# A change to a kernel

A Trainium2 kernel in raw Bass for eight cores. Each change is traced through the code before it is run; then its result is given, and at the end why.

## The inputs

From the reference program:

~~~python
kernel_name = 'mk_sandwich_d1_jaxref_1024_ee7b4f'
~~~

The reference program's inputs, by name, type and shape, before any split over the cores:

~~~text
L0_attn_x: float32 [8, 2048, 1024]
L0_attn_wq: float32 [1024, 1024]
L0_attn_wk: float32 [1024, 1024]
L0_attn_wv: float32 [1024, 1024]
L0_attn_wgq: float32 [1024, 512]
L0_attn_wgk: float32 [1024, 512]
L0_attn_wgv: float32 [1024, 512]
L0_attn_r_out_w: float32 [512, 1024]
L0_attn_gate_local_w: float32 [16, 64]
L0_attn_gate_remote_w: float32 [16, 64]
L0_attn_w_out: float32 [1024, 1024]
L0_ffn_packed_weight: int32 [262144]
L0_ffn_weight_scale: float32 [1]
L0_ffn_bias: float32 [1024]
~~~

## The kernel

This version passes the check below. Parts that the changes do not touch are left out, as marked.

~~~python
import contextlib
import numpy as np
import concourse.bass as bass
import concourse.mybir as mybir
from concourse.bass_utils import run_bass_kernel_spmd
from concourse.alu_op_type import AluOpType as OP
F32 = mybir.dt.float32
BF16 = mybir.dt.bfloat16
I32 = mybir.dt.int32
AF = mybir.ActivationFunctionType
AX = mybir.AxisListType.X
S = 2048
D = 1024
NT = 16
ND = 4
NSLOT = NT * ND
NEG = -1.0e30
MAGIC = 12582912.0
NUNIT = 24
def projection(i):
    return i if i < 8 else i + 4
class Count:
    def __init__(self, sem):
        self.sem = sem
        self.n = 0
    def inc(self, instr):
        self.n += 1
        instr.then_inc(self.sem, 1)
        return self.n
def build_program():
    nc = bass.Bass("TRN2", target_bir_lowering=False, detect_race_conditions=False)
    def hbm_in(name, shape, dt=F32):
        return nc.dram_tensor(name, shape, dt, kind="ExternalInput").ap()
# ... lines 34 to 51 left out
    y_h = nc.dram_tensor("y", [S, D], F32, kind="ExternalOutput").ap()
    def scratch(name, shape):
        return nc.dram_tensor(name, shape, F32, kind="Internal").ap()
# ... lines 55 to 61 left out
    sb = lambda name, shape, dt=F32: es.enter_context(nc.sbuf_tensor(name, shape, dt))
    sem = lambda name: es.enter_context(nc.semaphore(name))
    def generation(*tensors):
        with contextlib.ExitStack() as g:
            return [g.enter_context(nc.sbuf_tensor(*t)) for t in tensors]
    def region(name, size, *generations):
        out = [generation(*g) for g in generations]
        sb(name, [128, size])
        return out
    with es:
        ident = sb("identt", [128, 128])
# ... lines 73 to 80 left out
        col = lambda i, n=1: sm[:, i:i + n]
# ... lines 82 to 94 left out
        h_sum, (tern, Gp), (_, yo0, yo1, y1c, kT) = region(
            "RS", 8192,
            [(f"S{i}", [128, 4, 512], F32) for i in range(1, 5)],
            [("tern", [128, 8, 1024], BF16), ("Gp", [128, 4, 1024], F32)],
            [("ternk", [128, 4096], F32)] + [(f"yo{i}", [128, D], F32) for i in range(2)]
            + [("yone2", [128, D], F32), ("kT", [128, 8, 128], BF16)])
        yo = (yo0, yo1)
# ... lines 102 to 110 left out
        ao, y1 = ao_y1[0:2], (*ao_y1[2:4], y1c)
# ... lines 112 to 132 left out
        xs, mix, remg, z = (xs0, xs1), (mx0, mx1), (rm0, rm1), (z0, z1)
# ... lines 134 to 138 left out
        ppS = es.enter_context(nc.psum_tensor("ppS", [128, 4, 512], F32))
        psum = [ppS[:, i] for i in range(4)]
        psum += [es.enter_context(nc.psum_tensor(f"pp{i}", [128, 512], F32))[:] for i in range(4, 8)]
        c_st = 0
        c_mv = 48
        c_rs = 56
        c_nb = 60
        c_mx, c_sum = 64, 72
        c_l, c_r, c_nm = 80, 96, 112
        c_d, c_s, c_amax, c_t, c_fsc = 120, 121, 122, 123, 124
        ws_col, eps = col(126), col(127)
        low = col(88)
        unmagic = col(89)
        c_nb2 = 104
        d_id, d_small, d_gw = sem("d_id"), sem("d_small"), sem("d_gw")
        d_x = [sem(f"d_x{i}") for i in range(4)]
        d_wl = [sem(f"d_wl{i}") for i in range(2)]
        d_wr = [sem(f"d_wr{i}") for i in range(2)]
        d_vB = [sem(f"d_vB{i}") for i in range(4)]
        d_wg, d_wm, d_pk = sem("d_wg"), sem("d_wm"), sem("d_pk")
        d_gp = sem("d_gp")
        d_st = [sem(f"d_st{i}") for i in range(4)]
        d_gr = [sem(f"d_gr{i}") for i in range(2)]
# ... lines 162 to 168 left out
        d_y = [sem(f"d_y{i}") for i in range(2)]
# ... lines 170 to 173 left out
        p_sc, p_pt, p_pv, p_w = sem("p_sc"), sem("p_pt"), sem("p_pv"), sem("p_w")
        p_kT, p_f = sem("p_kT"), sem("p_f")
# ... lines 176 to 179 left out
        a_exp, a_pt, a_ao, a_rs2 = sem("a_exp"), sem("a_pt"), sem("a_ao"), sem("a_rs2")
        a_rs3, a_kT, a_rs4, a_n4 = sem("a_rs3"), sem("a_kT"), sem("a_rs4"), sem("a_n4")
        v_st1 = sem("v_st1")
        v_step, v_var1, v_h, v_pool, v_wg = (sem("v_step"), sem("v_var1"), sem("v_h"),
                                             sem("v_pool"), sem("v_wg"))
        v_eps, v_zero, v_wgc = sem("v_eps"), sem("v_zero"), sem("v_wgc")
        v_c11, v_c22, v_c12, v_s1, v_s3 = (sem("v_c11"), sem("v_c22"), sem("v_c12"), sem("v_s1"),
                                           sem("v_s3"))
        v_ls, v_lp, v_gr, v_rm = sem("v_ls"), sem("v_lp"), sem("v_gr"), sem("v_rm")
        v_nm, v_p2, v_r, v_mix = sem("v_nm"), sem("v_p2"), sem("v_r"), sem("v_mix")
        v_var2, v_y1, v_var3, v_k = sem("v_var2"), sem("v_y1"), sem("v_var3"), sem("v_k")
        v_z, v_var4, v_nb4 = sem("v_z"), sem("v_var4"), sem("v_nb4")
        g_sc, g_vd, g_y = sem("g_sc"), sem("g_vd"), sem("g_y")
        g_t, g_tv, g_s2, g_s4 = sem("g_t"), sem("g_tv"), sem("g_s2"), sem("g_s4")
        g_pk, g_tern, v_pk = sem("g_pk"), sem("g_tern"), sem("v_pk")
        def width(bk):
            return 64 * (bk + 1)
        def off(bk):
            return 32 if bk < 7 else 0
        def chunks(bk):
            return [min(128, width(bk) - 128 * c) for c in range((bk + 2) // 2)]
        def sync_program(E):
            def load_x(t):
                if t >= 4:
                    E.wait_ge(v_h, t - 3)
                E.dma_start(out=x_ring[t % 4][:], in_=x_h[128 * t:128 * (t + 1), :]
                            ).then_inc(d_x[t % 4], 16)
# ... lines 207 to 218 left out
            def load_vB(n, t):
                E.dma_start(out=t[:], in_=wv_h[n]).then_inc(d_vB[n], 16)
            load_x(0)
            E.dma_start(out=ident[:], in_=ident_h).then_inc(d_id, 16)
            load_w(0, 0)
            load_x(1)
# ... lines 225 to 271 left out
            def load_pk(i):
                if i:
                    E.wait_ge(v_pk, 4 * i)
                E.dma_start(out=pk0[:], in_=packed_h[:, 2 * i:2 * i + 2]).then_inc(d_pk, 16)
# ... lines 276 to 285 left out
            def load_k(T):
                E.dma_start(out=k_ring[T % 4][:], in_=k_d[T]).then_inc(d_k[T % 4], 16)
            def load_v(T):
                E.dma_start(out=v_ring[T % 4][:], in_=v_d[T]).then_inc(d_v[T % 4], 16)
            def load_q(T):
                E.dma_start(out=q_ring[T % 2][:], in_=q_d[T]).then_inc(d_q[T % 2], 16)
            def load_rem(T):
                E.dma_start(out=remg[T % 2][:], in_=rem_d[T]).then_inc(d_rm[T % 2], 16)
            def load_xs(T):
                E.dma_start(out=xs[T % 2][:], in_=x_h[128 * T:128 * (T + 1), :]
                            ).then_inc(d_xs[T % 2], 16)
            def store_rem(bk):
                for mp in range(4):
                    n = 4 * bk + mp
                    E.wait_ge(v_rm, n + 1)
                    E.dma_start(out=rem_d[2 * bk:2 * bk + 2, :, 256 * mp:256 * (mp + 1)
                                          ].rearrange("t p n -> p t n"),
                                in_=rst[n % 2][:]).then_inc(d_rs[n % 2], 16)
# ... lines 304 to 346 left out
            def store_y(f):
                E.wait_ge(g_y, f + 1)
                E.dma_start(out=y_h[128 * f:128 * (f + 1), :], in_=yo[f % 2][:]
                            ).then_inc(d_y[f % 2], 16)
            for T in range(2, NT):
                E.wait_ge(p_sc, 4 * ND * (T - 1))
                if T >= 3:
                    load_k(T)
                load_q(T)
                if T >= 3:
                    E.wait_ge(p_pv, ND * (T - 1))
                    if T >= 4:
                        E.wait_ge(g_vd, T - 3)
                    load_v(T)
                E.wait_ge(v_mix, 2 * (T - 1))
                load_rem(T)
                if T >= 3:
                    E.wait_ge(v_y1, T - 2)
                    load_xs(T - 1)
                if T >= 6:
                    store_y(T - 6)
            for f in range(NT - 6, NT):
                if f == NT - 6:
                    E.wait_ge(v_y1, NT - 2)
                    load_xs(NT - 1)
                store_y(f)
            for i in range(2):
                E.wait_ge(d_y[i], 16 * 8)
        def tensor_program(E):
            def transpose_h(t):
                E.wait_ge(v_h, t + 1)
                if t:
                    E.wait_ge(a_hT, 2 * t)
                for half in range(2):
                    for r in range(4):
                        c = 4 * half + r
                        i = E.matmul(psum[6 + half][:, 128 * r:128 * (r + 1)],
                                     h_tm[t % 2][:, 128 * c:128 * (c + 1)], ident[:],
                                     is_transpose=True, start=True, stop=True)
                    i.then_inc(p_hT, 1)
            def factors(u, p):
                P, r = divmod(u, 12)
                block = lambda tb, kh: hfm[:, 2 * P + tb, 4 * kh:4 * kh + 4]
                a = {1: block(0, 0), 2: block(0, 1), 3: h_sum[3], 4: block(1, 1), 5: h_sum[0], 6: h_sum[1],
                     7: h_sum[2]}[p]
                if r >= 8:
                    return a, {1: vB11, 2: vB21, 3: vB22, 4: v_sum[3], 5: v_sum[0], 6: v_sum[1],
                               7: v_sum[2]}[p]
                raw, total = w_raw[r % 2], w_sum[r % 2]
                return a, {1: raw[:, 0], 2: raw[:, 1], 3: raw[:, 3], 4: total[:, 3],
                           5: total[:, 0], 6: total[:, 1], 7: total[:, 2]}[p]
            def wait_weights(u, p):
# ... lines 399 to 412 left out
                else:
                    E.wait_ge(g_t, 4 * i + {5: 1, 6: 2, 7: 3, 4: 4}[p])
            def product(u, p, bank, start, done):
                wait_weights(u, p)
                a, b = factors(u, p)
# ... lines 418 to 428 left out
            def piece(u, p, bank, j, done):
                a, b = factors(u, p)
                cols = slice(128 * j, 128 * (j + 1))
                for k in range(4):
                    i = E.matmul(bank[:, cols], b[:, k], a[:, k, cols], start=(j == 0 and k == 0),
                                 stop=(j == 3 and k == 3), skip_group_check=True)
                if j == 3:
                    i.then_inc(done, 1)
            def bank_x(u):
                return psum[u % 2]
            def bank_y(u):
                return psum[2 + u % 2]
            def bank_z(u):
                return psum[3 if u == 1 else 4]
            def product_4(u):
                E.wait_ge(a_u3, u + 1)
                product(u, 4, bank_x(u), False, p_4)
            def product_3(u):
                E.wait_ge(v_c22, u + 1)
                product(u, 3, bank_y(u), False, p_3)
# ... lines 449 to 485 left out
            def latents():
                E.wait_ge(d_wg, 32)
                E.wait_ge(v_pool, 16)
                E.wait_ge(a_hT, 32)
                for bank, w in ((6, wgk_s), (7, wgv_s)):
                    for c in range(4):
                        for k in range(8):
                            i = E.matmul(psum[bank][:, 64 * c:64 * c + 64],
                                         w[:, k, 128 * c:128 * (c + 1)], pooled[:, k],
                                         start=(k == 0), stop=(k == 7))
                    i.then_inc(p_gkv, 1)
            def fold():
                E.wait_ge(d_wm, 32)
                E.wait_ge(a_gkv, 4)
                for ib in range(8):
                    if ib >= 2:
                        E.wait_ge(a_m, ib - 1)
                    for c in range(4):
                        i = E.matmul(psum[4 + ib % 2][:, 128 * c:128 * (c + 1)],
                                     wgqT_s[:, c, 128 * ib:128 * (ib + 1)], gkbd[:, c],
                                     start=True, stop=True)
                    i.then_inc(p_m, 1)
            def folded_values(c):
                for half in range(2):
                    n = 2 * c + half
                    if n == 0:
                        E.wait_ge(a_c21, NUNIT)
                        E.wait_ge(v_c12, NUNIT)
                    if n >= 3:
                        E.wait_ge(a_gp, n - 2)
                    E.matmul(psum[n % 3], gvbd[:, c], rout_s[:, c, 512 * half:512 * (half + 1)],
                             start=True, stop=True).then_inc(p_gp, 1)
# ... lines 518 to 606 left out
            def transpose_p(d, pair):
                t = d // ND
                E.wait_ge(g_sc, 2 * d + pair + 1)
                if d or pair:
                    E.wait_ge(a_pt, 2 * d + pair)
                else:
                    E.wait_ge(v_ls, NT)
                for hi in range(2):
                    for s in range(0 if t else 1, 2):
                        i = E.matmul(psum[4][:, 256 * hi + 128 * s:256 * hi + 128 * (s + 1)],
                                     Pb[d % 2][:, 2 * pair + hi, 128 * s:128 * (s + 1)], ident[:],
                                     is_transpose=True, start=True, stop=True)
                i.then_inc(p_pt, 1)
            def values(d):
                t, q = divmod(d, ND)
                E.wait_ge(a_pt, 2 * d + 2)
                if q == 0:
                    E.wait_ge(d_v[t % 4], 16 * (t // 4 + 1))
                    if t >= 2:
                        E.wait_ge(g_vd, t - 1)
                if d == 0:
                    E.wait_ge(a_lpT, NT)
                elif d % 2 == 0:
                    E.wait_ge(v_mix, d // 2)
                for pair in range(2):
                    p = 2 * q + pair
                    if t >= 2:
                        E.wait_ge(v_p2, 2 * (d - 2 * ND) + pair + 1)
                    for term in range(max(0, 1 - t), 3 if t >= 2 else 2):
                        for hi in range(2):
                            v = (v_ring[(t - 1) % 4], v_ring[(t - 2 if t >= 2 else t) % 4],
                                 v_diff[t % 2])[term]
                            probs = P2[pair][:, hi] if term == 2 else PT[pair][:, hi, term]
                            i = E.matmul(psum[5][64 * hi:64 * hi + 64,
                                                 128 * (p % 4):128 * (p % 4) + 128],
                                         v[:, 128 * p + 64 * hi:128 * p + 64 * hi + 64], probs,
                                         start=(term == max(0, 1 - t)),
                                         stop=(term == (2 if t >= 2 else 1)),
                                         tile_position=(0, 64 * hi))
                i.then_inc(p_pv, 1)
            def out_proj(w, half, *ks):
                for k in ks:
                    if k == 0:
                        E.wait_ge(v_mix, 2 * w + 1)
                        if w or half:
                            E.wait_ge(a_ao, 2 * w + half)
                        else:
                            E.wait_ge(d_wo, 32)
                            E.wait_ge(v_rm, 32)
                    if k == 4:
                        E.wait_ge(v_mix, 2 * w + 2)
                    wo = (wo_b if k >= 4 else wo_a)[:, k % 4, 512 * half:512 * (half + 1)]
                    i = E.matmul(psum[6], mix[w % 2][:, k], wo, start=(k == 0), stop=(k == 7))
                    if k == 7:
                        i.then_inc(p_w, 1)
            def transpose_k(e, half):
                if half:
                    E.wait_ge(a_kT, 2 * e + 1)
                else:
                    E.wait_ge(v_k, e + 1)
                    if e:
                        E.wait_ge(v_z, 2 * e)
                for r in range(4):
                    c = 4 * half + r
                    i = E.matmul(psum[7][:, 128 * r:128 * (r + 1)], u[:, 128 * c:128 * (c + 1)],
                                 ident[:], is_transpose=True, start=True, stop=True)
                i.then_inc(p_kT, 1)
            def ffn(f, half):
                E.wait_ge(a_kT, 2 * f + 2)
                if half:
                    E.wait_ge(v_z, 2 * f + 1)
                if f == 0 and half == 0:
                    E.wait_ge(g_tern, 16)
                for ic in range(8):
                    i = E.matmul(psum[7], kT[:, ic], tern[:, ic, 512 * half:512 * (half + 1)],
                                 start=(ic == 0), stop=(ic == 7))
                i.then_inc(p_f, 1)
            for d in range(ND * (NT + 3)):
                t, q = divmod(d, ND)
                w, e, f = t - 1, t - 2, t - 3
                dense, first, second = 0 <= w < NT, 0 <= e < NT, 0 <= f
                if d < NSLOT:
                    scores(d)
                lo = 4 * (q % 2)
                if dense:
                    out_proj(w, q // 2, lo)
                if 1 <= d <= NSLOT:
# ... lines 694 to 703 left out
                    out_proj(w, q // 2, lo + 3)
                if second and q == 0:
                    transpose_k(f, 1)
                if second and q in (1, 2):
                    ffn(f, q - 1)
                if first and q == 3:
                    transpose_k(e, 0)
                if 1 <= d <= NSLOT:
                    values(d - 1)
        def vector_program(E):
            step = Count(v_step)
            def chained(instr):
                E.wait_ge(v_step, step.inc(instr))
            def bn(c, src, half):
                return E.bn_stats(sm[:, c_st + 12 * c + 6 * half:c_st + 12 * c + 6 * half + 6],
                                  src[:, 512 * half:512 * (half + 1)])
            def aggregate(c):
                return E.bn_aggr(col(c_mv + 2 * c, 2), sm[:, c_st + 12 * c:c_st + 12 * c + 12])
            E.memset(eps, 1.0e-5).then_inc(v_eps, 1)
# ... lines 723 to 726 left out
            def statistics(t):
                xr = x_ring[t % 4]
                E.wait_ge(d_x[t % 4], 16 * (t // 4 + 1))
                if t:
                    E.wait_ge(v_var1, t)
                bn(0, xr, 0)
                bn(0, xr, 1).then_inc(v_st1, 1)
            def variance(t):
                E.wait_ge(v_st1, t + 1)
                if t:
                    E.wait_ge(a_rs1, t)
                aggregate(0).then_inc(v_var1, 1)
            def normalise(t):
                E.wait_ge(a_rs1, t + 1)
                chained(E.scalar_tensor_tensor(col(c_nb), col(c_mv), -1.0, col(c_rs), OP.mult,
                                               OP.mult))
                if t >= 2:
                    E.wait_ge(p_hT, 2 * (t - 1))
                E.tensor_scalar(h_tm[t % 2][:], x_ring[t % 4][:], col(c_rs), col(c_nb), OP.mult,
                                OP.add).then_inc(v_h, 1)
            def ln1(t):
                statistics(t)
                variance(t)
                normalise(t)
            def pool(t):
                E.wait_ge(a_hT, 2 * t + 2)
                j = t % 4
                E.reduce_sum(pooled[:, :, 4 * t:4 * t + 4],
                             hfm[:, t // 4, :, 128 * j:128 * (j + 1)].rearrange(
                                 "p k (s q) -> p k s q", q=32), axis=AX).then_inc(v_pool, 1)
# ... lines 757 to 790 left out
            def scale(u):
                return 0.125 if u % 12 < 4 else 1.0
            def block_11(u):
                E.wait_ge(p_2, u + 1)
                E.wait_ge(a_u1, u + 1)
                if u:
                    E.wait_ge(d_st[0], 16 * u)
                E.scalar_tensor_tensor(stage[0][:], psum[3 if u == 1 else 4], scale(u), U1[:],
                                       OP.mult, OP.add).then_inc(v_c11, 1)
            def block_22(u):
                E.wait_ge(p_5, u + 1)
                E.wait_ge(a_u3, u + 1)
                if u:
                    E.wait_ge(d_st[2], 16 * u)
                E.scalar_tensor_tensor(stage[2][:], psum[2 + u % 2], scale(u), U3[:],
                                       OP.mult, OP.add).then_inc(v_c22, 1)
            def block_12(u):
                E.wait_ge(p_3, u + 1)
                E.wait_ge(a_u2, u + 1)
                if u:
                    E.wait_ge(d_st[3], 16 * u)
                E.scalar_tensor_tensor(stage[3][:], psum[2 + u % 2], scale(u), U2[:],
                                       OP.mult, OP.add).then_inc(v_c12, 1)
# ... lines 814 to 845 left out
            def unpack(n):
                i, pos = divmod(n, 4)
                E.wait_ge(d_pk, 16 * (i + 1))
                if n:
                    E.wait_ge(g_pk, n)
                E.tensor_scalar(pk_t[:], pk0[:], 2 * pos, 3, OP.logical_shift_right, OP.bitwise_and
                                ).then_inc(v_pk, 1)
# ... lines 853 to 888 left out
            def gate_remote(bk, mp):
                n = 4 * bk + mp
                E.wait_ge(p_r, n + 1)
                if mp == 0:
                    E.wait_ge(d_grb[bk % 2], 32 * (bk // 2 + 1))
                if n >= 2:
                    E.wait_ge(d_rs[n % 2], 16 * (n // 2))
                E.tensor_tensor(rst[n % 2][:],
                                psum[6 + n % 2].rearrange("p (t n) -> p t n", t=2),
                                grb[bk % 2][:, :, 256 * mp:256 * (mp + 1)], OP.mult
                                ).then_inc(v_rm, 1)
# ... lines 900 to 920 left out
            def factor(d):
                t, q = divmod(d, ND)
                c = c_r + 4 * (d % 2)
                E.wait_ge(a_exp, 4 * d + 4)
                if d >= 2:
                    E.wait_ge(g_sc, 2 * d - 2)
                chained(E.reciprocal(col(c, 4), col(c_l + 4 * (d % 2), 4)))
                E.tensor_tensor(col(c, 4), col(c, 4), gl_s[:, t, 4 * q:4 * q + 4], OP.mult
                                ).then_inc(v_r, 1)
            def newest(d, pair):
                E.wait_ge(a_pt, 2 * d + pair + 1)
                E.wait_ge(p_pv, d)
                E.tensor_tensor(P2[pair][:], PT[pair][:, :, 1],
                                bass.AP(lower, 0, [[128, 128], [0, 2], [1, 128]]), OP.mult
                                ).then_inc(v_p2, 1)
            def mix_half(J):
                t, half = divmod(J, 2)
                E.wait_ge(p_pv, 2 * J + 2)
                if half == 0:
                    E.wait_ge(d_rm[t % 2], 16 * (t // 2 + 1))
                if t >= 2:
                    E.wait_ge(p_w, 2 * (t - 1))
                E.tensor_tensor(mix[t % 2][:, 4 * half:4 * half + 4].rearrange("p m n -> p (m n)"),
                                psum[5], remg[t % 2][:, 512 * half:512 * (half + 1)], OP.add
                                ).then_inc(v_mix, 1)
            def residual(e):
                E.wait_ge(a_rs2, e + 1)
                E.scalar_tensor_tensor(col(c_nb2 + e % 3), col(c_mv + 2), -1.0, col(c_rs + 1),
                                       OP.mult, OP.mult)
                if e >= 3:
                    E.wait_ge(g_y, e - 2)
                E.wait_ge(d_xs[e % 2], 16 * (e // 2 + 1))
                E.scalar_tensor_tensor(y1[e % 3][:], ao[e % 2][:], col(c_rs + 1), xs[e % 2][:],
                                       OP.mult, OP.add).then_inc(v_y1, 1)
            def centre(e):
                E.wait_ge(v_var3, e + 1)
                if e:
                    E.wait_ge(p_kT, 2 * e)
                chained(E.tensor_scalar(u[:], y1[e % 3][:], col(c_mv + 4), None, OP.subtract))
            def quantize(e):
                chained(E.reduce_max(col(c_amax), u[:], axis=AX, apply_absolute_value=True))
                E.wait_ge(a_rs3, e + 1)
                chained(E.tensor_scalar(col(c_d), col(c_amax), col(c_rs + 2), 1.0e-5, OP.mult,
                                        OP.max))
                chained(E.reciprocal(col(c_s), col(c_d)))
                chained(E.tensor_scalar(col(c_s), col(c_s), col(c_rs + 2), 127.0, OP.mult, OP.mult))
                E.tensor_scalar(u[:], u[:], col(c_s), MAGIC, OP.mult, OP.add).then_inc(v_k, 1)
                E.tensor_scalar(col(c_fsc + e % 2), col(c_d), ws_col, None, OP.mult)
            def ffn_out(f, half):
                hs = slice(512 * half, 512 * (half + 1))
                E.wait_ge(p_f, 2 * f + half + 1)
                if f >= 2:
                    E.wait_ge(a_n4, f - 1)
                E.scalar_tensor_tensor(z[f % 2][:, hs], psum[7], col(c_fsc + f % 2),
                                       bias_bc[:, hs], OP.mult, OP.add).then_inc(v_z, 1)
            for d in range(ND * (NT + 4)):
                t, q = divmod(d, ND)
                w, e, f, g = t - 1, t - 2, t - 3, t - 4
                dense, first, second, third = 0 <= w < NT, 0 <= e < NT, 0 <= f < NT, 0 <= g < NT
                if d % 2 and 3 <= d <= NSLOT + 1:
                    mix_half((d - 3) // 2)
                if d < NSLOT:
                    shift(d, 0)
                    shift(d, 1)
                if q == 0 and first:
                    E.wait_ge(a_ao, 2 * e + 2)
                    chained(bn(1, ao[e % 2], 1))
                    aggregate(1).then_inc(v_var2, 1)
                if q == 1 and third:
                    E.wait_ge(a_rs4, g + 1)
                    chained(E.scalar_tensor_tensor(col(c_t), col(c_mv + 6), -1.0, col(c_rs + 3),
                                                   OP.mult, OP.mult))
                    E.tensor_tensor(col(c_nb + 3), col(c_t), col(c_nb2 + g % 3), OP.add
                                    ).then_inc(v_nb4, 1)
                if q == 1 and first:
                    E.wait_ge(v_y1, e + 1)
                    bn(2, y1[e % 3], 0)
                if q == 2 and second:
                    ffn_out(f, 0)
                if q == 3 and second:
                    ffn_out(f, 1)
                if 2 * ND < d <= NSLOT:
                    newest(d - 1, 0)
# ... lines 1004 to 1009 left out
                if q == 1 and first:
                    chained(bn(2, y1[e % 3], 1))
                    aggregate(2).then_inc(v_var3, 1)
                    centre(e)
                if q == 2 and first:
                    quantize(e)
                if q == 3 and second:
                    E.wait_ge(v_z, 2 * f + 2)
                    bn(3, z[f % 2], 0)
                    chained(bn(3, z[f % 2], 1))
                    aggregate(3).then_inc(v_var4, 1)
                if q == 3 and dense:
                    E.wait_ge(a_ao, 2 * w + 1)
                    bn(1, ao[w % 2], 0)
                if d in (1, 2):
                    unpack(13 + d)
                if t == 0:
                    gate_remote(6 + q // 2, 2 * (q % 2))
                    gate_remote(6 + q // 2, 2 * (q % 2) + 1)
        def scalar_program(E):
            lns = Count(a_ln)
            def rsqrt(c, done):
                E.wait_ge(a_ln, lns.inc(E.activation(col(c_rs + c), col(c_mv + 2 * c + 1), AF.Ln,
                                                     bias=eps)))
                E.activation(col(c_rs + c), col(c_rs + c), AF.Exp, scale=-0.5).then_inc(done, 1)
            def rs1(t):
                E.wait_ge(v_var1, t + 1)
                if t:
                    E.wait_ge(v_h, t)
                rsqrt(0, a_rs1)
            def hT_out(t):
                for half in range(2):
                    E.wait_ge(p_hT, 2 * t + half + 1)
                    E.copy(hfm[:, t // 4, 4 * half:4 * half + 4, 128 * (t % 4):128 * (t % 4) + 128],
                           psum[6 + half][:].rearrange("p (k n) -> p k n", n=128)
                           ).then_inc(a_hT, 1)
            def scale(u):
                return 0.125 if u % 12 < 4 else 1.0
            def partial(u, out, done, taken, freed):
                E.wait_ge(done, u + 1)
                if u:
                    E.wait_ge(freed, u)
                E.activation(out[:], psum[u % 2], AF.Copy, scale=scale(u)).then_inc(taken, 1)
            def block_21(u):
                E.wait_ge(p_4, u + 1)
                if u:
                    E.wait_ge(d_st[1], 16 * u)
                E.activation(stage[1][:], psum[u % 2], AF.Copy, scale=scale(u)).then_inc(a_c21, 1)
            def store(u, n, done):
                P, r = divmod(u, 12)
                rows, half = int(n in (1, 2)), int(n in (2, 3))
                E.wait_ge(done, u + 1)
                if r >= 8:
                    out = v_d[8 * P + 4 * rows + r - 8, :, 512 * half:512 * (half + 1)]
# ... lines 1064 to 1103 left out
            def latents_out():
                E.wait_ge(v_zero, 1)
                for j, dst in ((0, gkbd), (1, gvbd)):
                    E.wait_ge(p_gkv, j + 1)
                    for hp in range(2):
                        rows = slice(64 * hp, 64 * hp + 64)
                        E.activation(dst[rows, :, 64 * hp:64 * hp + 64],
                                     psum[6 + j][rows, 0:256].rearrange("p (c n) -> p c n", n=64),
                                     AF.Copy, scale=1.0 / 32.0).then_inc(a_gkv, 1)
            def fold_out():
                for ib in range(8):
                    E.wait_ge(p_m, ib + 1)
                    E.copy(MW[:, ib, 32:544].rearrange("p (n h) -> p h n", h=8),
                           psum[4 + ib % 2][:].rearrange("p (h n) -> p h n", n=64)
                           ).then_inc(a_m, 1)
            def folded_values_out(c):
                for half in range(2):
                    n = 2 * c + half
                    E.wait_ge(p_gp, n + 1)
                    E.wait_ge(d_st[n % 4], 16 * (NUNIT + n // 4))
                    E.copy(stage[n % 4][:], psum[n % 3]).then_inc(a_gp, 1)
                    E.wait_ge(a_gp, n + 1)
                    E.dma_start(out=g_d[2 * c:2 * c + 2, :, 512 * half:512 * (half + 1)
                                        ].rearrange("h n o -> (h n) o"), in_=stage[n % 4][:]
                                ).then_inc(d_st[n % 4], 16)
# ... lines 1129 to 1134 left out
            def latent_exp(t):
                w = width(t // 2)
                E.wait_ge(v_ls, t + 1)
                E.activation(gtmp[:], gtmp[:], AF.Exp, scale=-1.0).then_inc(a_le, 1)
                E.activation(lp[t % 2][:, 0:w], lp[t % 2][:, 0:w], AF.Exp, scale=0.125
                             ).then_inc(a_le, 1)
            def latents_T_out(t):
# ... lines 1142 to 1156 left out
                if bk >= 2:
                    E.wait_ge(d_gr[bk % 2], 16 * (bk // 2))
                E.copy(grT[bk % 2][:, b], psum[3][0:16, 0:128]).then_inc(a_grT, 1)
            for t in range(NT):
                latent_exp(t)
# ... lines 1162 to 1166 left out
            def exps(d, pair):
                n = 256 if d >= ND else 128
                for hi in range(2):
                    j = 2 * pair + hi
                    E.wait_ge(v_nm, 2 * d + pair + 1)
                    if d >= 2:
                        E.wait_ge(p_pt, 2 * d - 2)
                    E.activation(Pb[d % 2][:, j, 256 - n:256], ppS[:, j, 384 - n:384],
                                 AF.Exp, bias=col(c_nm + 4 * (d % 2) + j),
                                 accum_out=col(c_l + 4 * (d % 2) + j)).then_inc(a_exp, 1)
            def p_out(d, pair):
                E.wait_ge(p_pt, 2 * d + pair + 1)
                if d:
                    E.wait_ge(p_pv, d)
                src = psum[4].rearrange("p (h s n) -> p h s n", s=2, n=128)
                if d >= ND:
                    E.copy(PT[pair][:], src).then_inc(a_pt, 1)
                else:
                    E.copy(PT[pair][:, :, 1], src[:, :, 1]).then_inc(a_pt, 1)
            def attn_out(w, half):
                E.wait_ge(p_w, 2 * w + half + 1)
                if w >= 2:
                    E.wait_ge(v_y1, w - 1)
                E.copy(ao[w % 2][:, 512 * half:512 * (half + 1)], psum[6]).then_inc(a_ao, 1)
            def kT_out(e, half):
                E.wait_ge(p_kT, 2 * e + half + 1)
                if e:
                    E.wait_ge(p_f, 2 * e)
                E.activation(kT[:, 4 * half:4 * half + 4],
                             psum[7].rearrange("p (c n) -> p c n", n=128), AF.Identity,
                             bias=unmagic).then_inc(a_kT, 1)
            for d in range(ND * (NT + 4)):
                t, q = divmod(d, ND)
                w, e, f, g = t - 1, t - 2, t - 3, t - 4
                dense, first, second, third = 0 <= w < NT, 0 <= e < NT, 0 <= f < NT, 0 <= g < NT
                if d < NSLOT:
                    exps(d, 0)
                if 1 <= d <= NSLOT:
                    p_out(d - 1, 0)
                if d < NSLOT:
                    exps(d, 1)
                if 1 <= d <= NSLOT:
                    p_out(d - 1, 1)
                if q == 0 and first:
                    E.wait_ge(v_var2, e + 1)
                    rsqrt(1, a_rs2)
                if q == 0 and third:
                    E.wait_ge(v_var4, g + 1)
                    if g:
                        E.wait_ge(a_n4, g)
                    rsqrt(3, a_rs4)
                if q == 0 and second:
                    kT_out(f, 1)
                if q == 1 and dense:
                    attn_out(w, 0)
                if q == 1 and third:
                    E.wait_ge(v_nb4, g + 1)
                    if g >= 2:
                        E.wait_ge(d_y[g % 2], 16 * (g // 2))
                    E.activation(yo[g % 2][:], z[g % 2][:], AF.Identity, scale=col(c_rs + 3),
                                 bias=col(c_nb + 3)).then_inc(a_n4, 1)
                if q == 2 and first:
                    E.wait_ge(v_var3, e + 1)
                    rsqrt(2, a_rs3)
                if q == 3 and dense:
                    attn_out(w, 1)
                if q == 3 and first:
                    kT_out(e, 0)
        def gpsimd_program(E):
            def weight_sums(i):
                slot = i % 2
                b11, b21, b12, b22 = [w_raw[slot][:, c] for c in range(4)]
                t1, t2, t3, t4 = [w_sum[slot][:, c] for c in range(4)]
                E.wait_ge(d_wl[slot], 16 * (i // 2 + 1))
                E.wait_ge(d_wr[slot], 16 * (i // 2 + 1))
                if i >= 2:
                    E.wait_ge(p_3, projection(i - 2) + 1)
                E.tensor_tensor(t1, b12, b11, OP.subtract).then_inc(g_t, 1)
                E.wait_ge(g_t, 4 * i + 1)
                E.tensor_tensor(t2, b22, t1, OP.subtract).then_inc(g_t, 1)
                E.tensor_tensor(t3, b22, b12, OP.subtract).then_inc(g_t, 1)
                E.wait_ge(g_t, 4 * i + 3)
                E.tensor_tensor(t4, b21, t2, OP.subtract).then_inc(g_t, 1)
# ... lines 1250 to 1276 left out
            def unpack(n):
                i, pos = divmod(n, 4)
                out = tern[:, 2 * i:2 * i + 2, 256 * pos:256 * (pos + 1)]
                E.wait_ge(v_pk, n + 1)
                if n == 0:
                    E.wait_ge(p_3, NUNIT)
                E.tensor_copy(out, pk_t[:]).then_inc(g_pk, 1)
                E.wait_ge(g_pk, n + 1)
                E.tensor_scalar(out, out, 1.0, None, OP.subtract).then_inc(g_tern, 1)
# ... lines 1286 to 1289 left out
                weight_sums(i)
            value_weight_sums()
            weight_sums(8)
            weight_sums(9)
            sums(1)
            for i in range(10, 16):
                weight_sums(i)
            for n in range(14):
                unpack(n)
            for d in range(ND * (NT + 4)):
                t, q = divmod(d, ND)
                n = 256 if t else 128
                if d < NSLOT:
                    E.wait_ge(v_r, d + 1)
                    for j in range(4):
                        i = E.tensor_scalar(Pb[d % 2][:, j, 256 - n:256], Pb[d % 2][:, j, 256 - n:256],
                                            col(c_r + 4 * (d % 2) + j), None, OP.mult)
                        if j % 2:
                            i.then_inc(g_sc, 1)
                if d in (1, 2):
                    unpack(13 + d)
                T, g = t + 1, t - 4
                if q == 3 and 2 <= T < NT:
                    E.wait_ge(d_v[T % 4], 16 * (T // 4 + 1))
                    if T >= 4:
                        E.wait_ge(p_pv, ND * (T - 1))
                    E.tensor_tensor(v_diff[T % 2][:], v_ring[T % 4][:], v_ring[(T - 2) % 4][:],
                                    OP.subtract).then_inc(g_vd, 1)
                if q == 1 and 0 <= g:
                    E.wait_ge(a_n4, g + 1)
                    E.tensor_tensor(yo[g % 2][:], yo[g % 2][:], y1[g % 3][:], OP.add
                                    ).then_inc(g_y, 1)
        with nc.Block() as block:
            @block.tensor
            def _(E):
                tensor_program(E)
            @block.vector
            def _(E):
                vector_program(E)
            @block.scalar
            def _(E):
                scalar_program(E)
            @block.gpsimd
            def _(E):
                gpsimd_program(E)
            @block.sync
            def _(E):
                sync_program(E)
    return nc
def _host_constants():
    ident = np.eye(128, dtype=np.float32)
    r = np.arange(128)[:, None]
    upper = (np.arange(128)[None, :] > r).astype(np.int32)
    lower = (r <= np.arange(128)[None, :]).astype(np.float32)
    n = np.repeat(np.arange(8), 8)[None, :]
    even = np.where(n <= r // 32, 0.0, NEG)
    odd = np.where(n <= 4 + r // 32, 0.0, NEG)
    return ident, upper, lower, np.concatenate([even, odd], axis=1).astype(np.float32)
# ... lines 1348 to 1352 left out
    ident, upper, lower, lmask = _host_constants()
    def by_blocks(w):
        return np.ascontiguousarray(f32(w).reshape(2, 4, 128, 2, 4, 128).transpose(4, 2, 3, 0, 1, 5)
                                    ).reshape(4, 128, 4, 512)
    def by_row(w):
        k = w.shape[0] // 128
        return np.ascontiguousarray(f32(w).reshape(k, 128, w.shape[1]).transpose(1, 0, 2))
# ... lines 1360 to 1375 left out
        ident=ident, upper=upper, lowerT=lower, lmask=lmask,
# ... lines 1377 to 1383 left out
~~~

## The check

Each version is built for the chip and then run in the instruction-level simulator with its race detector on. The run must end, and the outputs must be finite and agree with the reference within bounds. A version can fail by a data race, a semaphore race, a deadlock, NaN or inf, wrong values, a read of memory that it has not written, or a refusal by the build. The simulator fills memory that was never written with NaN and refuses most reads of bytes that still belong to an earlier tile.

## Change 1, to the kernel above

~~~diff
--- before.py
+++ after.py
@@ -149,6 +149,7 @@
         ws_col, eps = col(126), col(127)
         low = col(88)
         unmagic = col(89)
+        f_bank = {(13, 0): 7, (13, 1): 1, (14, 0): 4, (14, 1): 5, (15, 0): 0, (15, 1): 1}
         c_nb2 = 104
         d_id, d_small, d_gw = sem("d_id"), sem("d_small"), sem("d_gw")
         d_x = [sem(f"d_x{i}") for i in range(4)]
@@ -188,6 +189,7 @@
         v_ls, v_lp, v_gr, v_rm = sem("v_ls"), sem("v_lp"), sem("v_gr"), sem("v_rm")
         v_nm, v_p2, v_r, v_mix = sem("v_nm"), sem("v_p2"), sem("v_r"), sem("v_mix")
         v_var2, v_y1, v_var3, v_k = sem("v_var2"), sem("v_y1"), sem("v_var3"), sem("v_k")
+        v_yl, a_yl = sem("v_yl"), sem("a_yl")
         v_z, v_var4, v_nb4 = sem("v_z"), sem("v_var4"), sem("v_nb4")
         g_sc, g_vd, g_y = sem("g_sc"), sem("g_vd"), sem("g_y")
         g_t, g_tv, g_s2, g_s4 = sem("g_t"), sem("g_tv"), sem("g_s2"), sem("g_s4")
@@ -365,13 +367,17 @@
                     load_xs(T - 1)
                 if T >= 6:
                     store_y(T - 6)
-            for f in range(NT - 6, NT):
-                if f == NT - 6:
-                    E.wait_ge(v_y1, NT - 2)
-                    load_xs(NT - 1)
+            E.wait_ge(v_y1, NT - 2)
+            load_xs(NT - 1)
+            for f in range(NT - 6, NT - 1):
                 store_y(f)
-            for i in range(2):
-                E.wait_ge(d_y[i], 16 * 8)
+            for half in range(2):
+                E.wait_ge(a_yl, half + 1)
+                E.dma_start(out=y_h[128 * (NT - 1):128 * NT, 512 * half:512 * (half + 1)],
+                            in_=yo[(NT - 1) % 2][:, 512 * half:512 * (half + 1)]
+                            ).then_inc(d_y[(NT - 1) % 2], 16)
+            E.wait_ge(d_y[0], 16 * 8)
+            E.wait_ge(d_y[1], 16 * 9)
         def tensor_program(E):
             def transpose_h(t):
                 E.wait_ge(v_h, t + 1)
@@ -681,7 +687,50 @@
                     i = E.matmul(psum[7], kT[:, ic], tern[:, ic, 512 * half:512 * (half + 1)],
                                  start=(ic == 0), stop=(ic == 7))
                 i.then_inc(p_f, 1)
-            for d in range(ND * (NT + 3)):
+            def ending():
+                L = NT - 1
+                out_proj(L, 0, 0, 1)
+                transpose_p(NSLOT - 1, 0)
+                out_proj(L, 0, 2, 3)
+                transpose_p(NSLOT - 1, 1)
+                transpose_k(L - 2, 1)
+                values(NSLOT - 1)
+                E.wait_ge(a_exp, 4 * NSLOT)
+                for k in range(4):
+                    E.matmul(psum[0], mix[L % 2][:, k], wo_a[:, k, 512:1024], start=(k == 0),
+                             stop=False)
+                out_proj(L, 0, 4, 5, 6, 7)
+                for k in range(4):
+                    i = E.matmul(psum[0], mix[L % 2][:, 4 + k], wo_b[:, k, 512:1024], start=False,
+                                 stop=(k == 3))
+                i.then_inc(p_w, 1)
+                for f in (L - 2, L - 1, L):
+                    if f > L - 2:
+                        E.wait_ge(v_k, f + 1)
+                        for half in range(2):
+                            if f == L and half == 0:
+                                E.wait_ge(a_ao, 2 * L + 1)
+                            elif f == L:
+                                E.wait_ge(v_z, 2 * (L - 2) + 1)
+                            for r in range(4):
+                                c = 4 * half + r
+                                i = E.matmul(psum[(2 if f < L else 6) + half][:, 128 * r:128 * (r + 1)],
+                                             u[:, 128 * c:128 * (c + 1)], ident[:],
+                                             is_transpose=True, start=True, stop=True)
+                            i.then_inc(p_kT, 1)
+                    for half in range(2):
+                        if f == L and half == 0:
+                            E.wait_ge(a_ao, 2 * L + 2)
+                        elif f == L:
+                            E.wait_ge(v_z, 2 * (L - 2) + 2)
+                        for ic in range(8):
+                            if half == 0 and ic % 4 == 0:
+                                E.wait_ge(a_kT, 2 * f + (1 if ic == 0 and f > L - 2 else 2))
+                            i = E.matmul(psum[f_bank[f, half]], kT[:, ic],
+                                         tern[:, ic, 512 * half:512 * (half + 1)],
+                                         start=(ic == 0), stop=(ic == 7))
+                        i.then_inc(p_f, 1)
+            for d in range(NSLOT):
                 t, q = divmod(d, ND)
                 w, e, f = t - 1, t - 2, t - 3
                 dense, first, second = 0 <= w < NT, 0 <= e < NT, 0 <= f
@@ -710,6 +759,7 @@
                     transpose_k(e, 0)
                 if 1 <= d <= NSLOT:
                     values(d - 1)
+            ending()
         def vector_program(E):
             step = Count(v_step)
             def chained(instr):
@@ -971,9 +1021,65 @@
                 E.wait_ge(p_f, 2 * f + half + 1)
                 if f >= 2:
                     E.wait_ge(a_n4, f - 1)
-                E.scalar_tensor_tensor(z[f % 2][:, hs], psum[7], col(c_fsc + f % 2),
+                E.scalar_tensor_tensor(z[f % 2][:, hs], psum[f_bank.get((f, half), 7)], col(c_fsc + f % 2),
                                        bias_bc[:, hs], OP.mult, OP.add).then_inc(v_z, 1)
-            for d in range(ND * (NT + 4)):
+            def shift_of_z(g):
+                E.wait_ge(a_rs4, g + 1)
+                chained(E.scalar_tensor_tensor(col(c_t), col(c_mv + 6), -1.0, col(c_rs + 3),
+                                               OP.mult, OP.mult))
+                E.tensor_tensor(col(c_nb + 3), col(c_t), col(c_nb2 + g % 3), OP.add
+                                ).then_inc(v_nb4, 1)
+            def last_stats(c, rows, done):
+                bn(c, rows, 0)
+                chained(bn(c, rows, 1))
+                aggregate(c).then_inc(done, 1)
+            def ending():
+                L = NT - 1
+                E.wait_ge(a_ao, 2 * L)
+                chained(bn(1, ao[(L - 1) % 2], 1))
+                aggregate(1).then_inc(v_var2, 1)
+                shift_of_z(L - 3)
+                residual(L - 1)
+                newest(NSLOT - 1, 0)
+                newest(NSLOT - 1, 1)
+                E.wait_ge(v_y1, L)
+                last_stats(2, y1[(L - 1) % 3], v_var3)
+                mix_half(2 * L + 1)
+                centre(L - 1)
+                quantize(L - 1)
+                ffn_out(L - 2, 0)
+                E.wait_ge(a_ao, 2 * L + 1)
+                bn(1, ao[L % 2], 0)
+                ffn_out(L - 2, 1)
+                E.wait_ge(a_ao, 2 * L + 2)
+                chained(bn(1, ao[L % 2], 1))
+                aggregate(1).then_inc(v_var2, 1)
+                E.wait_ge(v_z, 2 * L - 2)
+                last_stats(3, z[(L - 2) % 2], v_var4)
+                residual(L)
+                E.wait_ge(v_y1, L + 1)
+                last_stats(2, y1[L % 3], v_var3)
+                shift_of_z(L - 2)
+                centre(L)
+                quantize(L)
+                ffn_out(L - 1, 0)
+                ffn_out(L - 1, 1)
+                E.wait_ge(v_z, 2 * L)
+                last_stats(3, z[(L - 1) % 2], v_var4)
+                shift_of_z(L - 1)
+                for half in range(2):
+                    ffn_out(L, half)
+                    E.wait_ge(v_z, 2 * L + half + 1)
+                    i = bn(3, z[L % 2], half)
+                chained(i)
+                aggregate(3).then_inc(v_var4, 1)
+                shift_of_z(L)
+                E.wait_ge(d_y[L % 2], 16 * (L // 2))
+                for half in range(2):
+                    hs = slice(512 * half, 512 * (half + 1))
+                    E.scalar_tensor_tensor(yo[L % 2][:, hs], z[L % 2][:, hs], col(c_rs + 3),
+                                           y1[L % 3][:, hs], OP.mult, OP.add).then_inc(v_yl, 1)
+            for d in range(NSLOT):
                 t, q = divmod(d, ND)
                 w, e, f, g = t - 1, t - 2, t - 3, t - 4
                 dense, first, second, third = 0 <= w < NT, 0 <= e < NT, 0 <= f < NT, 0 <= g < NT
@@ -987,11 +1093,7 @@
                     chained(bn(1, ao[e % 2], 1))
                     aggregate(1).then_inc(v_var2, 1)
                 if q == 1 and third:
-                    E.wait_ge(a_rs4, g + 1)
-                    chained(E.scalar_tensor_tensor(col(c_t), col(c_mv + 6), -1.0, col(c_rs + 3),
-                                                   OP.mult, OP.mult))
-                    E.tensor_tensor(col(c_nb + 3), col(c_t), col(c_nb2 + g % 3), OP.add
-                                    ).then_inc(v_nb4, 1)
+                    shift_of_z(g)
                 if q == 1 and first:
                     E.wait_ge(v_y1, e + 1)
                     bn(2, y1[e % 3], 0)
@@ -1026,6 +1128,7 @@
                 if t == 0:
                     gate_remote(6 + q // 2, 2 * (q % 2))
                     gate_remote(6 + q // 2, 2 * (q % 2) + 1)
+            ending()
         def scalar_program(E):
             lns = Count(a_ln)
             def rsqrt(c, done):
@@ -1187,15 +1290,59 @@
                 E.wait_ge(p_w, 2 * w + half + 1)
                 if w >= 2:
                     E.wait_ge(v_y1, w - 1)
-                E.copy(ao[w % 2][:, 512 * half:512 * (half + 1)], psum[6]).then_inc(a_ao, 1)
+                E.copy(ao[w % 2][:, 512 * half:512 * (half + 1)],
+                       psum[0 if w == NT - 1 and half else 6]).then_inc(a_ao, 1)
             def kT_out(e, half):
                 E.wait_ge(p_kT, 2 * e + half + 1)
                 if e:
                     E.wait_ge(p_f, 2 * e)
                 E.activation(kT[:, 4 * half:4 * half + 4],
-                             psum[7].rearrange("p (c n) -> p c n", n=128), AF.Identity,
+                             psum[(2 if e == NT - 2 else 6) + half if e >= NT - 2 else 7].rearrange("p (c n) -> p c n", n=128), AF.Identity,
                              bias=unmagic).then_inc(a_kT, 1)
-            for d in range(ND * (NT + 4)):
+            def rs4(g):
+                E.wait_ge(v_var4, g + 1)
+                if g:
+                    E.wait_ge(a_n4, g)
+                rsqrt(3, a_rs4)
+            def normalised(g):
+                E.wait_ge(v_nb4, g + 1)
+                if g >= 2:
+                    E.wait_ge(d_y[g % 2], 16 * (g // 2))
+                E.activation(yo[g % 2][:], z[g % 2][:], AF.Identity, scale=col(c_rs + 3),
+                             bias=col(c_nb + 3)).then_inc(a_n4, 1)
+            def ending():
+                L = NT - 1
+                rs4(L - 3)
+                E.wait_ge(v_var2, L)
+                rsqrt(1, a_rs2)
+                p_out(NSLOT - 1, 0)
+                normalised(L - 3)
+                p_out(NSLOT - 1, 1)
+                kT_out(L - 2, 1)
+                E.wait_ge(v_var3, L)
+                rsqrt(2, a_rs3)
+                attn_out(L, 0)
+                attn_out(L, 1)
+                E.wait_ge(v_var2, L + 1)
+                rsqrt(1, a_rs2)
+                kT_out(L - 1, 0)
+                kT_out(L - 1, 1)
+                rs4(L - 2)
+                normalised(L - 2)
+                E.wait_ge(v_var3, L + 1)
+                rsqrt(2, a_rs3)
+                kT_out(L, 0)
+                kT_out(L, 1)
+                rs4(L - 1)
+                normalised(L - 1)
+                rs4(L)
+                E.wait_ge(v_nb4, NT)
+                for half in range(2):
+                    hs = slice(512 * half, 512 * (half + 1))
+                    E.wait_ge(v_yl, half + 1)
+                    E.activation(yo[L % 2][:, hs], yo[L % 2][:, hs], AF.Identity,
+                                 bias=col(c_nb + 3)).then_inc(a_yl, 1)
+            for d in range(NSLOT):
                 t, q = divmod(d, ND)
                 w, e, f, g = t - 1, t - 2, t - 3, t - 4
                 dense, first, second, third = 0 <= w < NT, 0 <= e < NT, 0 <= f < NT, 0 <= g < NT
@@ -1211,20 +1358,13 @@
                     E.wait_ge(v_var2, e + 1)
                     rsqrt(1, a_rs2)
                 if q == 0 and third:
-                    E.wait_ge(v_var4, g + 1)
-                    if g:
-                        E.wait_ge(a_n4, g)
-                    rsqrt(3, a_rs4)
+                    rs4(g)
                 if q == 0 and second:
                     kT_out(f, 1)
                 if q == 1 and dense:
                     attn_out(w, 0)
                 if q == 1 and third:
-                    E.wait_ge(v_nb4, g + 1)
-                    if g >= 2:
-                        E.wait_ge(d_y[g % 2], 16 * (g // 2))
-                    E.activation(yo[g % 2][:], z[g % 2][:], AF.Identity, scale=col(c_rs + 3),
-                                 bias=col(c_nb + 3)).then_inc(a_n4, 1)
+                    normalised(g)
                 if q == 2 and first:
                     E.wait_ge(v_var3, e + 1)
                     rsqrt(2, a_rs3)
@@ -1232,6 +1372,7 @@
                     attn_out(w, 1)
                 if q == 3 and first:
                     kT_out(e, 0)
+            ending()
         def gpsimd_program(E):
             def weight_sums(i):
                 slot = i % 2
@@ -1296,7 +1437,11 @@
                 weight_sums(i)
             for n in range(14):
                 unpack(n)
-            for d in range(ND * (NT + 4)):
+            def add_rows(g):
+                E.wait_ge(a_n4, g + 1)
+                E.tensor_tensor(yo[g % 2][:], yo[g % 2][:], y1[g % 3][:], OP.add
+                                ).then_inc(g_y, 1)
+            for d in range(NSLOT):
                 t, q = divmod(d, ND)
                 n = 256 if t else 128
                 if d < NSLOT:
@@ -1316,9 +1461,9 @@
                     E.tensor_tensor(v_diff[T % 2][:], v_ring[T % 4][:], v_ring[(T - 2) % 4][:],
                                     OP.subtract).then_inc(g_vd, 1)
                 if q == 1 and 0 <= g:
-                    E.wait_ge(a_n4, g + 1)
-                    E.tensor_tensor(yo[g % 2][:], yo[g % 2][:], y1[g % 3][:], OP.add
-                                    ).then_inc(g_y, 1)
+                    add_rows(g)
+            for g in range(NT - 4, NT - 1):
+                add_rows(g)
         with nc.Block() as block:
             @block.tensor
             def _(E):
~~~

### Trace

1. The hunks, in order.
- `f_bank` maps (13,0)→7, (13,1)→1, (14,0)→4, (14,1)→5, (15,0)→0, (15,1)→1.
- New semaphores `v_yl`, `a_yl`.
- Sync tail: `load_xs(15)`, `store_y` 10..14, then row block 15 in two halves on `d_y[1]`, with final waits 128 and 144.
- Tensor: loop cut to d<64, plus `ending()` using banks 0..7, `kT`, `u`, `p_w`, `p_kT`, `p_f`.
- Vector: `ffn_out` bank lookup, `shift_of_z`, `last_stats`, `ending()`, loop cut to d<64.
- Scalar: bank selection in `attn_out` and `kT_out`, `rs4`, `normalised`, `ending()`.
- GpSimd: `add_rows`, loop cut, then g = 12..14.

2. State at the end of d=63, from the printed loops: `v_mix` 31, `a_ao` 30, `p_w` 30, `a_kT` 27, `p_kT` 27, `p_f` 26, `v_z` 26, `v_var2` 14, `v_var3` 14, `v_var4` 13, `v_y1` 14 (if the omitted vector lines call `residual`), `a_n4` 12, `g_y` 12, `a_pt` 126, `p_pv` 63, `a_exp` 256, `v_k` 14. The omitted lines of the vector and tensor loops are not guessed at; every tail item visible elsewhere reappears in the endings: `mix_half(31)`, `newest(63, ·)`, `residual(14)` and `(15)`, `values(63)`.

3. Does the tensor ending start? `out_proj(15,0,0,1)` needs `v_mix` 31 and `a_ao` 30, both reached. `transpose_p(63,0)` needs `g_sc` 127 and `a_pt` 126. `transpose_p(63,1)` needs `a_pt` 127 from scalar `p_out(63,0)`, which sits behind `rs4(12)` (`v_var4` 13, `a_n4` 12, both reached) and `v_var2` 15. Vector gives that first, after `a_ao` 30. No cycle so far.

4. Vector continues: `shift_of_z(12)` waits `a_rs4` 13, which scalar gives before its `v_var2` wait. `residual(14)` waits `a_rs2` 15, `g_y` 12, and `d_xs[0]` 128 (even blocks 0..14, eight loads). `newest(63,0/1)` wait `a_pt` 127 and 128. Scalar's `normalised(12)` between the two `p_out` calls needs `v_nb4` 13, already issued by vector before `residual(14)`, and `d_y[0]` 96 = stores 0,2,..,10. `store_y(10)` needs `g_y` 11, reached. Sync gets there after `v_y1` 14. Closed.

5. `values(63)` waits `a_pt` 128 and `v_p2` 111/112. `newest` ran for 8..62 in the loop, 110 increments, then two more. `p_pv` becomes 64, and `mix_half(31)` raises `v_mix` to 32. It comes after `last_stats(2)`, which depends only on `residual(14)`.

6. Bank 0 holds scores. Could the second half of `out_proj` overwrite them while something reads? `E.wait_ge(a_exp, 4 * NSLOT)` is 256, all exponentials. Each `exps` waits `v_nm`, so the vector's `shift` ends earlier as far as its printed semaphore shows. This clears banks 0..3. The open groups in banks 6 and 0 are in different 2 KiB banks, and the Trainium skill's PSUM page limits the clearing by a first matmul to its own bank, so interleaving them loses no partial sums. `out_proj` with k=7 gives `p_w` 31 and bank 0 gives 32. `attn_out(15,0)` reads bank 6 and `attn_out(15,1)` bank 0, as `psum[0 if w == NT - 1 and half else 6]` selects.

7. f=13 on tensor: `a_kT` 28 comes from `kT_out(13,1)`, needing `p_kT` 28 and `p_f` 26. The matmul then overwrites bank 7 after that read. Half 1 uses bank 1, free by `a_exp`. Vector reads bank 7 then 1, giving `v_z` 27 and 28. z[1] is free: `a_n4` 12.

8. f=14: `v_k` 15 comes from `quantize(14)`, needing `a_rs3` 15, which scalar makes before `attn_out`. Transposes go to banks 2 and 3, and `kT_out` picks `2 + half`. `kT_out(14,0)` waits `p_f` 28, so `kT` is not overwritten under f=13. Matmuls for ic 0..3 wait `a_kT` 29, ic 4..7 wait 30; the halves of `kT` are disjoint. Bank 4 is free after `a_pt` 128, bank 5 after `v_mix` 32; tensor waited for both.

9. f=15: `v_k` 16. Transposes into bank 6 wait `a_ao` 31; bank 7 waits `v_z` 27. The product in bank 0 waits `a_ao` 32, in bank 1 `v_z` 28. `kT_out(15, ·)` waits `p_f` 30 and reads 6 + half. `centre(15)` waits `p_kT` 30 before rewriting `u`. All four reuses are guarded.

10. Could scalar and vector block each other in the middle? Scalar: `v_var2` 16 needs vector's `ffn_out(13, ·)` and `a_ao` 32, already past. `rs4(13)` needs `v_var4` 14, issued by vector before `residual(15)`. `residual(15)` needs `a_rs2` 16 and `g_y` 13 (`add_rows(12)`, `a_n4` 13). `shift_of_z(13)` needs `a_rs4` 14. `normalised(13)` needs `v_nb4` 14 and `d_y[1]` 96 = stores 1..11. `rsqrt(2)` needs `v_var3` 16, set before `shift_of_z(13)`; `quantize(15)` then runs. The chain moves.

11. Last blocks: `ffn_out(14, ·)` need `p_f` 29/30 and `a_n4` 13; `v_var4` 15; `rs4(14)` follows `kT_out(15, ·)` and `a_n4` 14. `shift_of_z(14)` gives `v_nb4` 15; `normalised(14)` waits `d_y[0]` 112 (stores 0..12). `ffn_out(15,·)` need `p_f` 31/32 and `a_n4` 14, which frees z[1]. `rs4(15)` waits `a_n4` 15, protecting `c_rs+3` and `c_nb+3` while `normalised(14)` reads them. Vector's `shift_of_z(15)` needs `a_rs4` 16, so its overwrite of `c_nb+3` is ordered too.

12. Small columns: `c_nb2 + e % 3` gets slot 2 for e=14, slot 0 for 15. Slot 0 was read for g=12 before `residual(15)`; slots 1 and 2 serve g=13 and 14 later. `c_fsc` slot 0 is written by `quantize(14)` and read by `ffn_out(14)`; slot 1 is rewritten by `quantize(15)` after `ffn_out(13,1)`. The DVE page warns of stale same-engine reads; later `chained` waits lie between these writes and reads, and `last_stats` chains its second `bn` before `aggregate`.

13. The new output path: vector writes yo[1] = z·rs + y1 after `d_y[1]` 112, which is seven odd stores 1..13; `store_y(13)` needs `g_y` 14, from `add_rows(13)`. `z` is covered by the `v_z` 32 wait, `y1[0]` by `v_y1` 16. Scalar waits `v_nb4` 16 and `v_yl`, adds the bias −mean·rs + `c_nb2`, the value the old two-step form added. Operands are SBUF float32. Is the shared `d_y[1]` ambiguous with two half stores in flight? The DMA page warns only when an intermediate count is waited for; here only the full 144 = 16·(7+2) is awaited, and 112 was met before either half was issued. `d_y[0]` totals 128 (stores 0..14).

14. GpSimd adds 0..11 in the loop, 12..14 after; block 15 is not added there, and no one waits `g_y` 16 or `a_n4` 16. `add_rows(14)` works on yo[0] and y1[2], which the new output path of block 15 leaves alone.

15. No fault emerges. The riskiest access is the reuse of banks 0 and 1 for the output projection and the last feed-forward products; `E.wait_ge(a_exp, 4 * NSLOT)`, then `a_ao` 32 and `v_z` 28, close it. The residual risk sits in the omitted lines. The forecast is that the run ends with correct values.

Verdict before the run: it passes the check (chance of passing: 88 in 100).

### Result

The version passed the check. It also gave the right result on a Trainium2 chip.

## Why change 1 passed

A near version failed with a data race:

~~~text
PsumBankConflict: PSUM bank conflict (core 0): PE WRITE(pp7) and the earlier Activation READ(pp7) both use PSUM bank 7, partitions 0-31, and nothing orders them: the earlier instruction is Activation instruction #894 and engine PE is only synchronized with Activation instructions through #893.
Prior Instruction I-10767 : ACT Activation out=[dt.bfloat16@kT_set+512:[[1024, 128], [1, 512]]] in=[dt.float32@pp7_set:[[512, 128], [1, 512]], dt.float32@small_set+89:[[128, 128], [1, 1]], 1, 0] func=ActivationFunctionType.Identity  update:S[a_kT]++1
[cut]
~~~

From that version to this one:

~~~diff
--- before.py
+++ after.py
@@ -726,5 +726,5 @@
                         for ic in range(8):
                             if half == 0 and ic % 4 == 0:
-                                E.wait_ge(a_kT, 2 * f + 1 + ic // 4)
+                                E.wait_ge(a_kT, 2 * f + (1 if ic == 0 and f > L - 2 else 2))
                             i = E.matmul(psum[f_bank[f, half]], kT[:, ic],
                                          tern[:, ic, 512 * half:512 * (half + 1)],
~~~

The riskiest place is the first half of `f` = 13, the only ending product that reuses the bank its own `kT` came from. `f_bank[(13, 0)]` is 7, and `kT_out(13, 1)` reads `psum[7]` and then raises `a_kT` to 28. The first trip waits for `2 * f + (1 if ic == 0 and f > L - 2 else 2)`. With L = 15, `f > 13` is false, so that wait is 28, and bank 7 is written only after the read.

The near version waited `2 * f + 1 + ic // 4`, which is 27 at ic = 0. `kT_out(13, 0)` had already met that. The message's read, into `kT_set+512` from `pp7_set`, fits half 1 of `kT_out(13, ·)`: 4 × 128 = 512. The ACT instruction just before it in `ending()` is `p_out(63, 1)`, likely #893, for which `values(63)` waits by `a_pt` 128. The writing matmul is likely one of ic 0 to 3; the message does not name it.

For `f` = 14 and 15 the early wait is safe: transposes use banks 2, 3 and 6, 7, products 4, 5 and 0, 1. The rule, no unordered PE write and ACT read in one bank and quadrant, is in the message and the Trainium skill's PSUM page.

The trace in hindsight. The forecast was right, and step 7 decided it: `a_kT` 28 comes from `kT_out(13,1)`, and "The matmul then overwrites bank 7 after that read". The near version breaks exactly this order. Step 15 named banks 0 and 1 as the riskiest access instead; those waits do hold. Step 2 leaned on left-out lines for `residual` in the loop and said so. Step 5's 110 increments also need the left-out `newest` call for pair 1, which it did not say. The pass settles, for the simulator, the doubt about those left-out lines; the chip run also gave the right result.

To carry over. When a wait on a copied operand is split so that a matmul can start after its first half, check whether the output bank is one that the copy of the second half still reads, separately for each iteration whose banks differ.
